# A change to a kernel

A Trainium2 kernel in raw Bass for eight cores. Each change is traced through the code before it is run; then its result is given, and at the end why.

## The inputs

From the reference program:

~~~python
kernel_name = 'mk_seq_postln_d1_jaxref_4096_18357c'
def setup_inputs(seed: int = 0):
    np.random.seed(seed)
    _w = jnp.asarray
    def _L0_attn_setup():
        import jax, jax.numpy as jnp
        import numpy as np
        NUM_HEADS = 32
        NUM_KV_HEADS = 8
        HEAD_DIM = 128
        HIDDEN = 4096
        BLOCK_SIZE = 16
        NUM_BLOCKS = 512
        BLOCKS_PER_REQ = 256
        B, S = (1, 2048)
        ROPE_BASE = 10000.0
        def _rope_cos_sin(seq_len, dim, dtype):
            inv_freq = 1.0 / ROPE_BASE ** (jnp.arange(0, dim, 2, dtype=jnp.float32) / dim)
            t = jnp.arange(seq_len, dtype=jnp.float32)
            freqs = jnp.outer(t, inv_freq)
            emb = jnp.concatenate([freqs, freqs], -1)
            return (jnp.cos(emb).astype(dtype), jnp.sin(emb).astype(dtype))
        def _rotate_half(x):
            d = x.shape[-1] // 2
            return jnp.concatenate([-x[..., d:], x[..., :d]], axis=-1)
        key = jax.random.key(seed)
        ks = jax.random.split(key, 6)
        sc = 0.02
        return {'hidden_states': jax.random.normal(ks[0], (B, S, HIDDEN), jnp.float32), 'k_cache': jax.random.normal(ks[1], (NUM_BLOCKS, NUM_KV_HEADS, BLOCK_SIZE, HEAD_DIM), jnp.float32), 'v_cache': jax.random.normal(ks[2], (NUM_BLOCKS, NUM_KV_HEADS, BLOCK_SIZE, HEAD_DIM), jnp.float32), 'Wq': jax.random.normal(ks[3], (HIDDEN, HIDDEN), jnp.float32) * sc, 'Wo': jax.random.normal(ks[4], (HIDDEN, HIDDEN), jnp.float32) * sc, 'block_table': jax.random.randint(ks[5], (BLOCKS_PER_REQ,), 0, NUM_BLOCKS, jnp.int32)}
    _L0_attn_in = _L0_attn_setup()
    def _L0_ffn_setup():
        import jax, jax.numpy as jnp
        import numpy as np
        UNITS = 4096
        INPUT_SIZE = 4096
        COMPRESSED = INPUT_SIZE * UNITS // 8
        key = jax.random.key(seed)
        k1, k2 = jax.random.split(key)
        x = jax.random.normal(k1, (2, 4096, INPUT_SIZE), dtype=jnp.float32)
        kernel = jax.random.randint(k2, (COMPRESSED,), -1, 2, dtype=jnp.int32).astype(jnp.int8)
        return {'x': x, 'kernel': kernel}
    _L0_ffn_in = _L0_ffn_setup()
    _d = {
        "L0_attn_hidden_states": _L0_attn_in["hidden_states"],
        "L0_attn_k_cache": _L0_attn_in["k_cache"],
        "L0_attn_v_cache": _L0_attn_in["v_cache"],
        "L0_attn_Wq": _L0_attn_in["Wq"],
        "L0_attn_Wo": _L0_attn_in["Wo"],
        "L0_attn_block_table": _L0_attn_in["block_table"],
        "L0_ffn_kernel": _L0_ffn_in["kernel"],
    }
    _x0 = _d["L0_attn_hidden_states"]
    _d["L0_attn_hidden_states"] = jax.random.normal(jax.random.fold_in(jax.random.key(seed), 1), (4, 4096, 4096), dtype=_x0.dtype)
    del _x0
    return _d
~~~

## The kernel

This version passes the check below.

~~~python
import contextlib
import numpy as np
import ml_dtypes
import concourse.bass as bass
import concourse.mybir as mybir
from concourse.bass import IndirectOffsetOnAxis
from concourse.bass_utils import run_bass_kernel_spmd
F32 = mybir.dt.float32
BF16 = mybir.dt.bfloat16
I32 = mybir.dt.int32
I8 = mybir.dt.int8
AF = mybir.ActivationFunctionType
ALU = mybir.AluOpType
NCORES = 8
T = 2048
D = 4096
NH = 32
HD = 128
NKV = 8
NBLK, BS, NSEL = 512, 16, 256
HT = T // 2
NSTEP = 16
NU = 32
UNITS = NSTEP * 4 * NU
NROW = T // 128
NOB = 16
SCALE = float(np.float32(1.0) / np.float32(np.sqrt(np.float32(128.0))))
CSHIFT = 10.0
EPS = 1e-5
SEQ = 4096
_NC_CACHE = None
def _host_tables(core):
    inv_freq = (np.float32(1.0) /
                np.power(np.float32(10000.0),
                         np.arange(0, HD, 2, dtype=np.float32) / np.float32(HD)))
    t = np.arange(SEQ, dtype=np.float32)
    freqs = np.outer(t, inv_freq).astype(np.float32)
    emb = np.concatenate([freqs, freqs], -1)
    cos = np.cos(emb).astype(np.float32)
    sin = np.sin(emb).astype(np.float32)
    off = (core % 2) * T
    cosT = np.ascontiguousarray(cos[off:off + T].T)
    sinT = np.ascontiguousarray(sin[off:off + T].T)
    sinT[64:] = -sinT[64:]
    return cosT.astype(ml_dtypes.bfloat16), sinT.astype(ml_dtypes.bfloat16)
def _staged_order():
    pro = ([("x", i) for i in range(4)] + [("wq", 0)] + [("x", i) for i in range(4, 8)]
           + [("k", 0), ("wq", 1), ("wq", 2)])
    heads = [[] for _ in range(64)]
    heads[0] = [("wq", 3), ("wq", 4)]
    heads[1] = [("k", 1), ("wq", 5)]
    heads[2] = [("wq", 6), ("wq", 7)]
    heads[3] = [("wq", 8), ("wq", 9)]
    for hd in range(4, 27):
        if hd % 4 == 1:
            heads[hd].append(("k", hd // 4 + 1))
            continue
        if hd % 4 == 2:
            heads[hd].append(("wq", hd + 5))
        if hd + 6 < 32:
            heads[hd].append(("wq", hd + 6))
    heads[28] = [("x", 8), ("x", 9)]
    heads[29] = [("x", 10), ("x", 11), ("x", 12)]
    heads[30] = [("x", 13), ("x", 14), ("x", 15), ("k", 8)]
    for hd in range(32, 64):
        heads[hd].append(("wo", hd - 32))
        if hd % 4 == 1 and hd // 4 + 1 < NSTEP:
            heads[hd].append(("k", hd // 4 + 1))
    return pro, heads
PRO, HEADS = _staged_order()
ITEM = {it: k for k, it in enumerate(PRO + [it for one in HEADS for it in one])}
STAGED = {}
_seen = [0, 0]
for _it, _k in ITEM.items():
    _seen[_k % 2] += 32 if _it[0] == "k" else 16
    STAGED[_it] = _seen[_k % 2]
TURNED = PRO[:10]
def _moved(it):
    k = ITEM[it]
    return 16 * (k // 2 + 1 - len(TURNED) // 2)
def _turned(k):
    return ("v_t", "a_t")[k % 2], k // 2 + 1
def _proj(u):
    if u >= 0 and u % NU == 1:
        u += 1
    if u < NU:
        return 64 + 6 * max(0, u - 15)
    if u < 992:
        return min(2048, 96 + 2 * (u + 1) + min(96, max(0, u - 31)))
    if u < 1024:
        return 2048 + 3 * (u - 991)
    return min(4096, 2144 + 2 * (u - 1023))
ROTATE = {}
for _u in range(UNITS):
    for _t in range(_proj(_u - 1) // 32, _proj(_u) // 32):
        ROTATE.setdefault(_u + 1, []).append(_t)
NV = 16
def _added(u):
    hd, j = divmod(u, NU)
    return NV * hd + max(1, j // 2)
def _sum_bank(hd, half):
    if hd == 63:
        return 7 - half
    return 7 - (_proj((hd + 1) * NU + (9, 11)[half] - 1) // 32) % 2
START = (0, 0, 2, 4, 16, 18, 22, 24, 32, 34, 38, 40, 48, 50, 54, 56)
NPOS = START[-1] + NOB
TILES = [(q, row) for q in range(NPOS) for row in range(NROW) if START[row] <= q < START[row] + NOB]
LAST = [TILES.index((START[row] + NOB - 1, row)) for row in range(NROW)]
PASSED = [0]
for _q in range(NPOS):
    PASSED.append(PASSED[-1] + sum(q == _q for q, _ in TILES))
BEHIND = {"first": 0, "fold": 2, "ffn0": 6, "add0": 7, "ffn1": 8, "add1": 9, "second": 11}
STAGES = {}
_at = -6
for _row in range(NROW):
    _at = max(LAST[_row], _at + 6)
    for _name, _d in BEHIND.items():
        STAGES.setdefault(_at + _d, []).append((_name, _row))
NTILE = max(STAGES) + 1
MOMENTS = {}
for _w in range(NTILE):
    for _name, _row in STAGES.get(_w, ()):
        if _name in ("first", "add1"):
            MOMENTS[_name, _row] = len(MOMENTS) + 1
def _quarter(m, k):
    kind, i = TURNED[k // 4]
    c = k % 4 * 8
    if kind == "x":
        return m.xT.rearrange("p (c t) -> p c t", t=HT)[:, c:c + 8, i * 128:(i + 1) * 128]
    to = m.wqT[0] if kind == "wq" else m.K[0]
    return to.rearrange("p (c o) -> p c o", o=128)[:, c:c + 8, :]
class _Mem:
    pass
SEMS = (
    "d_const", "d_id", "d_stg0", "d_stg1", "d_tr0", "d_tr1", "d_v0", "d_v1", "d_cs",
    "d_wst0", "d_wst1", "d_wl0", "d_wl1", "d_wos", "d_wb0", "d_wb1", "d_cx0", "d_cx1",
    "d_ct0", "d_ct1", "d_ct2", "d_ct3", "d_ct4", "d_z0", "d_z1", "d_z2", "d_z3", "d_z4", "d_z5",
    "d_xs", "d_y0", "d_y1", "d_y2", "d_y3", "d_y4", "d_y5", "d_fk",
    "d_r0", "d_r1", "d_r2", "d_r3",
    "p_t", "p_a", "p_s", "p_ctx", "p_sum", "p_w", "p_f",
    "a_t", "a_e", "a_cx", "a_sr", "a_std",
    "v_idx", "v_t", "v_ro", "v_q", "v_acc", "v_rec", "v_cx", "v_w", "v_l", "v_mv", "v_fold", "v_f",
    "v_y",
)
def sync_program(e, m):
    def slot(it):
        return m.stg[ITEM[it] % 2]
    def transpose(it, out):
        e.wait_ge(m.d_stg[ITEM[it] % 2], STAGED[it])
        e.dma_start(out=out, in_=slot(it), transpose=True).then_inc(m.d_tr[ITEM[it] % 2], 16)
    def x_block(i):
        if i == 8:
            e.wait_ge(m.p_a, 64)
        o = (i % 8) * 128
        transpose(("x", i), m.xT.rearrange("p (c t) -> p c t", t=HT)[:, :, o:o + 128])
    def wq_block(n):
        if n >= 2:
            e.wait_ge(m.p_a, 2 * n - 2)
            e.wait_ge(m.d_wst[n % 2], 16 * min(n // 2, 16))
        if n < 32:
            transpose(("wq", n), m.wqT[n % 2].rearrange("p (c o) -> p c o", o=128))
        else:
            e.dma_start(out=m.wqT[n % 2], in_=m.wqTs[n - 32, :, :]).then_inc(m.d_wl[n % 2], 16)
    def wq_store(n):
        if n:
            e.wait_ge(m.d_tr[ITEM["wq", n] % 2], _moved(("wq", n)))
        e.dma_start(out=m.wqTs[n, :, :], in_=m.wqT[n % 2]).then_inc(m.d_wst[n % 2], 16)
    def k_block(s):
        if s >= 2:
            e.wait_ge(m.p_s, 128 * (s - 1))
        transpose(("k", s), m.K[s % 2].rearrange("p (c q) -> p c q", q=128))
    def wo_block(i):
        if i:
            e.wait_ge(m.d_wos, 16 * i)
        transpose(("wo", i), m.wor.rearrange("p (c o) -> p c o", o=128))
    def wo_store(i):
        e.wait_ge(m.d_tr[ITEM["wo", i] % 2], _moved(("wo", i)))
        e.dma_start(out=m.woTs[i, :, :], in_=m.wor).then_inc(m.d_wos, 16)
    def cx_store(hd):
        s, h = divmod(hd, 4)
        head = (s % 8) * 4 + h
        t0 = (s // 8) * HT
        e.wait_ge(m.v_cx, hd + 1)
        e.dma_start(out=m.ctx_s[head, :, t0:t0 + HT], in_=m.ctxn[hd % 2]
                    ).then_inc(m.d_cx[hd % 2], 16)
    def tables(half):
        if half:
            e.wait_ge(m.v_ro, 64)
        t0 = half * HT
        e.dma_start(out=m.cos, in_=m.cos_in[:, t0:t0 + HT]).then_inc(m.d_cs, 16)
        e.dma_start(out=m.sin, in_=m.sin_in[:, t0:t0 + HT]).then_inc(m.d_cs, 16)
    def wo_load(q):
        if q < 2:
            e.wait_ge(m.p_a, 128)
        else:
            e.wait_ge(m.p_w, PASSED[q - 1])
        if q < NOB:
            e.wait_ge(m.d_wos, 16 * (2 * q + 2))
        b = q % NOB
        for h in range(2):
            e.dma_start(out=m.woT[q % 2][:, h * 4096:(h + 1) * 4096],
                        in_=m.woTs[2 * b + h, :, :]).then_inc(m.d_wb[q % 2], 16)
    def cx_load(row):
        if row == 4:
            e.wait_ge(m.p_s, UNITS)
        elif row > 4:
            e.wait_ge(m.p_w, LAST[row - 5] + 1)
        for k in range(2):
            e.wait_ge(m.d_cx[k], 16 * (16 if row < 8 else 32))
        e.dma_start(out=m.ctxT[row % 5].rearrange("p (h t) -> p h t", t=128),
                    in_=m.ctx_s[:, :, row * 128:(row + 1) * 128].rearrange("h d t -> d h t")
                    ).then_inc(m.d_ct[row % 5], 16)
    e.dma_start(out=m.ident, in_=m.ident_c).then_inc(m.d_id, 16)
    e.dma_start(out=m.idx[:, :], in_=m.bt_in.rearrange("(b p) -> p b", p=128),
                allow_slow_non_contiguous=True).then_inc(m.d_const, 16)
    e.dma_start(out=m.ones[:, :], in_=m.ones_c).then_inc(m.d_const, 16)
    e.dma_start(out=m.konst[:, :], in_=m.konst_c).then_inc(m.d_const, 16)
    tables(0)
    wq_block(1)
    e.wait_ge(m.a_t, 2 * 5)
    e.wait_ge(m.v_t, 2 * 5)
    wq_store(0)
    wq_block(2)
    wq_store(1)
    wq_store(2)
    for hd in range(64):
        if hd < 28 and hd != 2:
            n = hd + 3 if hd == 0 else hd + 3 if hd == 1 else hd + 4
            wq_block(n)
            wq_store(n)
        if hd == 2:
            wq_block(5)
            wq_store(5)
        if hd in (28, 29):
            wq_block(hd + 4)
        if hd == 32:
            wq_block(34)
        if hd == 29:
            for i in range(8, 11):
                x_block(i)
            tables(1)
        if hd == 30:
            x_block(12)
            x_block(13)
        if hd:
            cx_store(hd - 1)
        if hd == 2:
            wq_block(6)
            wq_store(6)
        if hd == 29:
            x_block(11)
        if hd == 30:
            x_block(14)
            x_block(15)
        if 32 <= hd < 61:
            wq_block(hd + 3)
        if hd == 30:
            k_block(8)
        elif hd % 4 == 1 and hd // 4 + 1 < NSTEP and hd != 29:
            k_block(hd // 4 + 1)
        if hd >= 32:
            if hd > 32:
                wo_store(hd - 33)
            wo_block(hd - 32)
        if hd == 62:
            wo_load(0)
            wo_load(1)
            for row in range(4):
                cx_load(row)
    wo_store(31)
    wo_load(2)
    wo_load(3)
    cx_store(63)
    cx_load(4)
    for q in range(2, NPOS):
        if q + 2 < NPOS:
            wo_load(q + 2)
        for row in range(NROW - 5):
            if START[row] + NOB == q + 1:
                cx_load(row + 5)
def gpsimd_program(e, m):
    def stage(it):
        k = ITEM[it]
        kind, i = it
        if k >= 12:
            e.wait_ge(m.d_tr[k % 2], 16 * (k // 2 - 5))
        elif k >= 2:
            e.wait_ge(m.p_t, 4 * (k - 1))
        if kind != "k":
            src = {"x": m.x_in, "wq": m.wq_in, "wo": m.wo_in}[kind]
            e.dma_start(out=m.stg[k % 2], in_=src[i * 128:(i + 1) * 128, :]
                        ).then_inc(m.d_stg[k % 2], 16)
            return
        hk = i % NKV
        if i == 0:
            e.wait_ge(m.v_idx, 16)
        for b in range(2):
            e.indirect_dma_start(m.stg[k % 2][:, b * 2048:(b + 1) * 2048], None,
                                 m.kc_in.rearrange("b h r d -> (b h) (r d)"),
                                 IndirectOffsetOnAxis(m.idxh[:, b * 8 + hk:b * 8 + hk + 1], 0)
                                 ).then_inc(m.d_stg[k % 2], 16)
        if i >= 2:
            e.wait_ge(m.p_ctx, 128 * (i - 1))
        for b in range(2):
            e.indirect_dma_start(m.V[i % 2][:, b * 2048:(b + 1) * 2048], None,
                                 m.vc_in.rearrange("b h r d -> (b h) (r d)"),
                                 IndirectOffsetOnAxis(m.idxh[:, b * 8 + hk:b * 8 + hk + 1], 0)
                                 ).then_inc(m.d_v[i % 2], 16)
    def x_load(row):
        e.dma_start(out=m.z[row % 6], in_=m.x_in[row * 128:(row + 1) * 128, :]
                    ).then_inc(m.d_z[row % 6], 16)
    def fw_load(c):
        e.dma_start(out=m.fw[c], in_=m.fk_in[c * 128:(c + 1) * 128, :]).then_inc(m.d_fk, 16)
    def y_store(row):
        e.wait_ge(m.v_y, row + 1)
        e.dma_start(out=m.y_out[row * 128:(row + 1) * 128, :], in_=m.z[row % 6]
                    ).then_inc(m.d_y[row % 6], 16)
    e.wait_ge(m.d_id, 16)
    for it in PRO:
        stage(it)
    for one in HEADS:
        for it in one:
            stage(it)
    e.wait_ge(m.p_a, 128)
    x_load(0)
    for k in range(2):
        e.wait_ge(m.d_tr[k], 16 * ((len(ITEM) + 1 - k) // 2 - 5))
    x_load(1)
    e.wait_ge(m.p_ctx, UNITS)
    e.wait_ge(m.v_acc, NV * 64)
    x_load(2)
    e.wait_ge(m.p_sum, 128)
    x_load(3)
    e.wait_ge(m.d_wos, 16 * 32)
    for c in range(4):
        e.wait_ge(m.p_w, 8 + 4 * c)
        fw_load(c)
    e.wait_ge(m.v_cx, 64)
    for k in range(2):
        e.wait_ge(m.d_cx[k], 16 * 32)
    for row in (4, 5):
        e.wait_ge(m.p_w, 8 * row - 8)
        x_load(row)
    for row in range(NROW):
        y_store(row)
        if row + 6 < NROW:
            e.wait_ge(m.d_y[row % 6], 16 * (row // 6 + 1))
            x_load(row + 6)
    for k in range(6):
        e.wait_ge(m.d_y[k], 16 * ((NROW + 5 - k) // 6))
def tensor_program(e, m):
    PA = m.PA
    in_bank = {6: None, 7: None}
    sums_in = {6: 0, 7: 0}
    sums = 0
    def bank(b, n=512):
        return PA[:, b * 512:b * 512 + n]
    def turn(i):
        if i == 0:
            e.wait_ge(m.d_id, 16)
        it = TURNED[i]
        e.wait_ge(m.d_stg[i % 2], STAGED[it])
        for k in range(4 * i, 4 * i + 4):
            if k >= 3:
                taker, count = _turned(k - 3)
                if taker == "v_t":
                    e.wait_ge(m.v_t, count)
                else:
                    e.wait_ge(m.a_t, count)
            for c in range(8):
                o = (k % 4) * 1024 + c * 128
                p = (k % 3) * 1024 + c * 128
                mm = e.matmul(PA[:, p:p + 128], m.stg[i % 2][:, o:o + 128], m.ident,
                              start=True, stop=True)
            mm.then_inc(m.p_t, 1)
    def project(k):
        a, c = divmod(k, 32)
        n, tt = divmod(a, 2)
        b = 6 + a % 2
        if c == 0:
            if tt == 0:
                if n == 0:
                    e.wait_ge(m.v_t, 10)
                    e.wait_ge(m.a_t, 10)
                elif n < 32:
                    e.wait_ge(m.d_tr[ITEM["wq", n] % 2], _moved(("wq", n)))
                else:
                    e.wait_ge(m.d_wl[n % 2], 16 * ((n - 32) // 2 + 1))
            if a == 1:
                e.wait_ge(m.v_t, 18)
                e.wait_ge(m.a_t, 18)
            if n == 32:
                x0 = n // 4 + tt * 4
                for x in range(x0, x0 + 4):
                    e.wait_ge(m.d_tr[ITEM["x", x] % 2], _moved(("x", x)))
            if a >= 2:
                e.wait_ge(m.v_ro, a - 1)
            if sums_in[b]:
                e.wait_ge(m.a_sr, sums_in[b])
            in_bank[b] = a
        mm = e.matmul(bank(b), m.wqT[n % 2][:, c * 128:(c + 1) * 128],
                      m.xT[:, c * HT + tt * 512:c * HT + tt * 512 + 512],
                      start=(c == 0), stop=(c == 31))
        if c == 31:
            mm.then_inc(m.p_a, 1)
    def scores(u):
        s = u // 128
        hd, j = divmod(u, NU)
        if u % 128 == 0:
            if s:
                e.wait_ge(m.d_tr[ITEM["k", s] % 2], _moved(("k", s)))
            else:
                e.wait_ge(m.v_t, 20)
                e.wait_ge(m.a_t, 20)
        if j == 0:
            e.wait_ge(m.v_q, 2 * hd + 2)
        if u >= 2:
            e.wait_ge(m.a_e, u - 1)
        kc = m.K[s % 2][:, j * 128:(j + 1) * 128]
        b = (u % 2) * 2
        q = m.qT[:, (hd % 4) * HT:(hd % 4 + 1) * HT]
        e.matmul(bank(b), kc, q[:, 0:512], start=True, stop=True)
        e.matmul(bank(b + 1), kc, q[:, 512:HT], start=True, stop=True
                 ).then_inc(m.p_s, 1)
    def context(u):
        s = u // 128
        hd, j = divmod(u, NU)
        if u % 128 == 0:
            e.wait_ge(m.d_v[s % 2], 32 * (s // 2 + 1))
        e.wait_ge(m.a_e, u + 1)
        if j == 0 and hd:
            e.wait_ge(m.a_cx, hd)
        vc = m.V[s % 2][:, j * 128:(j + 1) * 128]
        E = m.E[u % 14]
        e.matmul(bank(4), vc, E[:, 0:512], start=(j == 0), stop=(j == 31))
        e.matmul(bank(5), vc, E[:, 512:1024], start=(j == 0), stop=(j == 31)
                 ).then_inc(m.p_ctx, 1)
    def head_sums(hd, half):
        nonlocal sums
        b = _sum_bank(hd, half)
        e.wait_ge(m.v_acc, NV * (hd + 1))
        if in_bank[b] is not None:
            e.wait_ge(m.v_ro, in_bank[b] + 1)
        if sums_in[b]:
            e.wait_ge(m.a_sr, sums_in[b])
        sums += 1
        sums_in[b] = sums
        o = half * 512
        e.matmul(bank(b)[0:1, :], m.ones[:, 0:1], m.acc[:, o:o + 512], start=True, stop=True
                 ).then_inc(m.p_sum, 1)
    def out_tile(w):
        q, row = TILES[w]
        if w == 0:
            e.wait_ge(m.a_e, UNITS)
        if w == PASSED[q]:
            e.wait_ge(m.d_wb[q % 2], 32 * (q // 2 + 1))
        if q == START[row]:
            e.wait_ge(m.d_ct[row % 5], 16 * (row // 5 + 1))
        if w >= 4:
            e.wait_ge(m.v_w, w - 3)
        wo = m.woT[q % 2].rearrange("p (h c o) -> p c h o", h=2, o=128)
        for c in range(NH):
            mm = e.matmul(bank(w % 4, 256), m.ctxT[row % 5][:, c * 128:(c + 1) * 128],
                          wo[:, c, :, :], start=(c == 0), stop=(c == NH - 1))
        mm.then_inc(m.p_w, 1)
    def ffn(row, half):
        if half == 0:
            e.wait_ge(m.d_xs, 16 * (row + 1))
            if row == 0:
                e.wait_ge(m.d_fk, 64)
                e.wait_ge(m.a_cx, 64)
                e.wait_ge(m.a_sr, 128)
        if row or half:
            e.wait_ge(m.v_f, 2 * row + half)
        for ic in range(4):
            for nn in range(4):
                o = half * 2048 + nn * 512
                mm = e.matmul(bank(4 + nn), m.xsT[:, ic * 128:(ic + 1) * 128],
                              m.fw[ic][:, o:o + 512], start=(ic == 0), stop=(ic == 3))
        mm.then_inc(m.p_f, 1)
    for i, it in enumerate(TURNED):
        turn(i)
        if it == ("wq", 0):
            for k in range(32):
                project(k)
        elif it == ("x", 7):
            for k in range(32, 64):
                project(k)
    scores(0)
    for u in range(UNITS):
        hd, j = divmod(u, NU)
        if u + 1 < UNITS:
            scores(u + 1)
        if j == 0 and hd:
            context(u - 1)
        elif j == 2:
            context(u - 2)
            context(u - 1)
        elif j >= 3:
            context(u - 1)
        if hd and j in (9, 11):
            head_sums(hd - 1, j // 11)
        for k in range(_proj(u - 1), _proj(u)):
            project(k)
    context(UNITS - 1)
    head_sums(63, 0)
    head_sums(63, 1)
    for w in range(NTILE):
        if w < len(TILES):
            out_tile(w)
        for name, row in STAGES.get(w, ()):
            if name == "ffn0":
                ffn(row, 0)
            elif name == "ffn1":
                ffn(row, 1)
def scalar_program(e, m):
    PA = m.PA
    def evacuate(hd):
        e.wait_ge(m.p_ctx, NU * (hd + 1))
        if hd:
            e.wait_ge(m.v_cx, hd)
        e.copy(m.cxf, PA[:, 2048:3072]).then_inc(m.a_cx, 1)
    def sums_row(hd, half):
        b = _sum_bank(hd, half)
        e.wait_ge(m.p_sum, 2 * hd + half + 1)
        if hd:
            e.wait_ge(m.v_cx, hd)
        e.copy(m.rcp[0:1, half * 512:(half + 1) * 512], PA[0:1, b * 512:b * 512 + 512]
               ).then_inc(m.a_sr, 1)
    def row_out(hd):
        e.wait_ge(m.a_sr, 2 * hd + 2)
        e.dma_start(out=m.sum_s[hd % 2:hd % 2 + 1, :], in_=m.rcp[0:1, :]).then_inc(m.d_r0, 16)
    def row_in(hd):
        e.wait_ge(m.d_r0, 16 * (hd + 1))
        e.dma_start(out=m.scol[:, :], in_=m.sum_s[hd % 2, :].rearrange("(p i) -> p i", i=8)
                    ).then_inc(m.d_r1, 16)
    def inverse_out(hd):
        e.wait_ge(m.v_rec, hd + 1)
        e.dma_start(out=m.inv_s[hd % 2, :].rearrange("(p i) -> p i", i=8), in_=m.rcol[:, :]
                    ).then_inc(m.d_r2, 16)
    def inverse_in(hd):
        e.wait_ge(m.d_r2, 16 * (hd + 1))
        e.dma_start(out=m.rcp, in_=m.inv_s[hd % 2, :].partition_broadcast(128)
                    ).then_inc(m.d_r3, 16)
    def xs_transpose(row):
        e.wait_ge(m.v_fold, row + 1)
        if row:
            e.wait_ge(m.p_f, 2 * row)
        e.dma_start(out=m.xsT.rearrange("p (c t) -> p c t", t=128), in_=m.xsb, transpose=True
                    ).then_inc(m.d_xs, 16)
    def deviation(k, row):
        mv = m.mv[row % 2]
        e.wait_ge(m.v_mv, k)
        e.activation(mv[:, 2:3], mv[:, 1:2], AF.Sqrt, m.konst[:, 1:2], 1.0).then_inc(m.a_std, 1)
    for k in range(1, 4 * len(TURNED), 2):
        p = (k % 3) * 1024
        e.wait_ge(m.p_t, k + 1)
        e.copy(_quarter(m, k), PA[:, p:p + 1024].rearrange("p (c o) -> p c o", o=128)
               ).then_inc(m.a_t, 1)
    e.wait_ge(m.d_const, 48)
    for u in range(UNITS):
        hd, j = divmod(u, NU)
        e.wait_ge(m.p_s, u + 1)
        if u >= 14:
            e.wait_ge(m.p_ctx, u - 13)
            e.wait_ge(m.v_acc, _added(u - 14))
        b = (u % 2) * 1024
        e.activation(m.E[u % 14], PA[:, b:b + 1024], AF.Exp, m.konst[:, 0:1], SCALE
                     ).then_inc(m.a_e, 1)
        if not hd:
            continue
        if j == 1:
            evacuate(hd - 1)
        if j in (11, 14):
            sums_row(hd - 1, j // 14)
        if j == 15:
            row_out(hd - 1)
        if j == 17:
            row_in(hd - 1)
        if j == 22:
            inverse_out(hd - 1)
        if j == 25:
            inverse_in(hd - 1)
    evacuate(63)
    sums_row(63, 0)
    sums_row(63, 1)
    row_out(63)
    row_in(63)
    inverse_out(63)
    inverse_in(63)
    for (name, row), k in MOMENTS.items():
        deviation(k, row)
        if name == "first":
            xs_transpose(row)
def vector_program(e, m):
    PA = m.PA
    steps = 0
    def rotate(a):
        b = 6 + a % 2
        t0 = (a % 2) * 512
        ps = PA[:, b * 512:b * 512 + 512]
        e.wait_ge(m.d_cs, 32 * (a // 64 + 1))
        e.wait_ge(m.p_a, a + 1)
        if a:
            e.wait_ge(m.v_q, a)
        e.tensor_mul(m.t1[0:64, :], ps[64:128, :], m.sin[64:128, t0:t0 + 512])
        e.tensor_mul(m.t1[64:128, :], ps[0:64, :], m.sin[0:64, t0:t0 + 512])
        e.tensor_mul(m.t2, ps, m.cos[:, t0:t0 + 512]).then_inc(m.v_ro, 1)
        n = a // 2
        o = (n % 4) * HT + t0
        if n >= 4 and t0 == 0:
            e.wait_ge(m.p_s, NU * (n - 3))
        e.wait_ge(m.v_ro, a + 1)
        e.tensor_add(m.qT[:, o:o + 512], m.t1, m.t2).then_inc(m.v_q, 1)
    def add_pair(hd, g):
        E = m.E2[(hd * 16 + g) % 7]
        e.wait_ge(m.a_e, hd * NU + 2 * g + 2)
        if g == 1:
            if hd:
                e.wait_ge(m.v_acc, NV * hd)
            e.tensor_add(m.acc2, m.E2[(hd * 16) % 7], E).then_inc(m.v_acc, 1)
        else:
            e.wait_ge(m.v_acc, NV * hd + g - 1)
            e.tensor_add(m.acc2, m.acc2, E).then_inc(m.v_acc, 1)
    def halves(hd):
        if hd:
            e.wait_ge(m.p_sum, 2 * hd)
        e.wait_ge(m.v_acc, NV * hd + NV - 1)
        e.tensor_add(m.acc, m.acc2[:, 0:1024], m.acc2[:, 1024:2048]).then_inc(m.v_acc, 1)
    def normalize(hd):
        e.wait_ge(m.a_cx, hd + 1)
        e.wait_ge(m.d_r3, 16 * (hd + 1))
        if hd >= 2:
            e.wait_ge(m.d_cx[hd % 2], 16 * (hd // 2))
        e.tensor_mul(m.ctxn[hd % 2], m.cxf, m.rcp).then_inc(m.v_cx, 1)
    def invert(hd):
        e.wait_ge(m.d_r1, 16 * (hd + 1))
        if hd:
            e.wait_ge(m.d_r2, 16 * hd)
        e.reciprocal(m.rcol[:, :], m.scol[:, :]).then_inc(m.v_rec, 1)
    def step():
        nonlocal steps
        steps += 1
        return steps
    def out_tile(w):
        q, row = TILES[w]
        z = m.z[row % 6][:, q % NOB * 256:(q % NOB + 1) * 256]
        e.wait_ge(m.p_w, w + 1)
        if q == START[row]:
            e.wait_ge(m.d_z[row % 6], 16 * (row // 6 + 1))
        e.tensor_add(z, PA[:, (w % 4) * 512:(w % 4) * 512 + 256], z).then_inc(m.v_w, 1)
    def moments(row, c0, c1):
        z, bn = m.z[row % 6], m.bn[row % 2]
        for c in range(c0, c1):
            e.bn_stats(bn[:, 6 * c:6 * c + 6], z[:, c * 512:(c + 1) * 512]).then_inc(m.v_l, 1)
            step()
    def together(row):
        e.wait_ge(m.v_l, steps)
        e.bn_aggr(m.mv[row % 2][:, 0:2], m.bn[row % 2][:, :]).then_inc(m.v_mv, 1)
    def scale_row(row, name, sem):
        mv, z = m.mv[row % 2], m.z[row % 6]
        e.wait_ge(m.a_std, MOMENTS[name, row])
        e.reciprocal(mv[:, 3:4], mv[:, 2:3]).then_inc(m.v_l, 1)
        e.wait_ge(m.v_l, step())
        e.tensor_scalar(z, z, mv[:, 0:1], mv[:, 3:4], op0=ALU.subtract, op1=ALU.mult
                        ).then_inc(sem, 1)
    def fold(row):
        z = m.z[row % 6]
        scale_row(row, "first", m.v_l)
        e.wait_ge(m.v_l, step())
        e.tensor_add(m.f1, z[:, 0:1024], z[:, 1024:2048]).then_inc(m.v_l, 1)
        for o in (2048, 3072):
            e.wait_ge(m.v_l, step())
            e.tensor_add(m.f1, m.f1, z[:, o:o + 1024]).then_inc(m.v_l, 1)
        e.wait_ge(m.v_l, step())
        if row:
            e.wait_ge(m.d_xs, 16 * row)
        e.tensor_add(m.xsb, m.f1[:, 0:512], m.f1[:, 512:1024]).then_inc(m.v_fold, 1)
    def add_ffn(row, half):
        zh = m.z[row % 6][:, half * 2048:(half + 1) * 2048]
        e.wait_ge(m.p_f, 2 * row + half + 1)
        e.tensor_add(zh, PA[:, 2048:4096], zh).then_inc(m.v_f, 1)
        e.wait_ge(m.v_f, 2 * row + half + 1)
        moments(row, 4 * half, 4 * half + 4)
    e.wait_ge(m.d_const, 48)
    for b in range(2):
        for hk in range(NKV):
            e.tensor_scalar(m.idxh[:, b * 8 + hk:b * 8 + hk + 1], m.idx[:, b:b + 1], 8, hk,
                            op0=ALU.mult, op1=ALU.add).then_inc(m.v_idx, 1)
    for k in range(0, 4 * len(TURNED), 2):
        p = (k % 3) * 1024
        e.wait_ge(m.p_t, k + 1)
        e.tensor_copy(_quarter(m, k), PA[:, p:p + 1024].rearrange("p (c o) -> p c o", o=128)
                      ).then_inc(m.v_t, 1)
        if k == 22:
            rotate(0)
        if k == 38:
            rotate(1)
    for u in range(UNITS):
        hd, j = divmod(u, NU)
        if j % 2 and j >= 3:
            add_pair(hd, j // 2)
        if j == 31:
            halves(hd)
        for a in ROTATE.get(u, ()):
            rotate(a)
        if hd and j == 18:
            invert(hd - 1)
        if hd and j == 27:
            normalize(hd - 1)
    invert(63)
    normalize(63)
    for w in range(NTILE):
        if w < len(TILES):
            out_tile(w)
        for name, row in STAGES.get(w, ()):
            if name == "first":
                e.wait_ge(m.v_w, LAST[row] + 1)
                moments(row, 0, 8)
                together(row)
            elif name == "fold":
                fold(row)
            elif name == "add0":
                add_ffn(row, 0)
            elif name == "add1":
                add_ffn(row, 1)
                together(row)
            elif name == "second":
                scale_row(row, "add1", m.v_y)
def build_nc():
    nc = bass.Bass("TRN2", target_bir_lowering=False)
    m = _Mem()
    def dram(name, shape, dtype, kind="Internal"):
        return nc.dram_tensor(name, shape, dtype, kind=kind).ap()
    m.x_in = dram("x_in", [T, D], F32, "ExternalInput")
    m.wq_in = dram("wq_in", [D, D], F32, "ExternalInput")
    m.wo_in = dram("wo_in", [D, D], F32, "ExternalInput")
    m.kc_in = dram("kc_in", [NBLK, NKV, BS, HD], F32, "ExternalInput")
    m.vc_in = dram("vc_in", [NBLK, NKV, BS, HD], F32, "ExternalInput")
    m.bt_in = dram("bt_in", [NSEL], I32, "ExternalInput")
    m.fk_in = dram("fk_in", [512, D], I8, "ExternalInput")
    m.cos_in = dram("cos_in", [HD, T], BF16, "ExternalInput")
    m.sin_in = dram("sin_in", [HD, T], BF16, "ExternalInput")
    m.y_out = dram("y_out", [T, D], F32, "ExternalOutput")
    m.wqTs = dram("wqT_s", [32, 128, 4096], BF16)
    m.woTs = dram("woT_s", [32, 128, 4096], BF16)
    m.ctx_s = dram("ctx_s", [NH, HD, T], BF16)
    m.sum_s = dram("sum_s", [2, HT], F32)
    m.inv_s = dram("inv_s", [2, HT], F32)
    m.ones_c = nc.inline_tensor(np.ones((128, 1), dtype=np.float32), name="ones_c").ap()
    m.ident_c = nc.inline_tensor(np.eye(128, dtype=np.float32).astype(ml_dtypes.bfloat16),
                                 name="ident_c").ap()
    m.konst_c = nc.inline_tensor(
        np.tile(np.array([[-CSHIFT, EPS, 0.0, 0.0]], dtype=np.float32), (128, 1)),
        name="konst_c").ap()
    base = (nc.sbuf_base + 63) // 64 * 64
    def at(name, off, cols, dtype):
        return nc.alloc_sbuf_tensor_at(name, [128, cols], dtype, offset=base + off)[:, :]
    m.xT = at("xT", 0, 32768, BF16)
    m.qT = at("qT", 65536, 4096, BF16)
    m.E2 = [at(f"E{k}", 73728 + 4096 * k if k < 6 else 176128, 2048, BF16) for k in range(7)]
    m.E = [m.E2[k // 2][:, k % 2 * 1024:(k % 2 + 1) * 1024] for k in range(14)]
    m.ident = at("ident", 73728, 128, BF16)
    m.K = [at(f"K{k}", 98304 + 8192 * k, 4096, BF16) for k in range(2)]
    m.V = [at(f"V{k}", 114688 + 8192 * k, 4096, BF16) for k in range(2)]
    m.wqT = [at(f"wqT{k}", 131072 + 8192 * k, 4096, BF16) for k in range(2)]
    m.stg = [at(f"stg{k}", 147456 + 8192 * k, 4096, BF16) for k in range(2)]
    m.acc2 = at("acc2", 163840, 2048, F32)
    m.acc = at("acc", 172032, 1024, F32)
    m.rcp = at("rcp", 180224, 1024, F32)
    m.cxf = at("cxf", 184320, 1024, F32)
    m.ctxn = [at(f"ctxn{k}", 188416 + 2048 * k, 1024, BF16) for k in range(2)]
    m.t1 = at("ta", 192512, 512, F32)
    m.t2 = at("tb", 194560, 512, F32)
    m.cos = at("cos", 196608, 1024, BF16)
    m.sin = at("sin", 198656, 1024, BF16)
    m.wor = at("wor", 200704, 4096, BF16)
    m.woT = [at(f"woT{k}", 16384 * k, 8192, BF16) for k in range(2)]
    m.ctxT = [at(f"ctxT{k}", 32768 + 8192 * k, 4096, BF16) for k in range(5)]
    m.z = [at(f"z{k}", o, 4096, F32)
           for k, o in enumerate((131072, 147456, 73728, 163840, 180224, 90112))]
    m.fw = [at(f"fw{k}", o, 4096, BF16) for k, o in enumerate((106496, 114688, 122880, 196608))]
    m.f1 = at("fold", 204800, 1024, F32)
    m.xsb = at("xsb", 208896, 512, BF16)
    m.xsT = at("xsT", 209920, 512, BF16)
    m.idx = nc.alloc_sbuf_tensor_at("idx", [128, 2], I32, offset=base + 210944)
    m.idxh = nc.alloc_sbuf_tensor_at("idxh", [128, 16], I32, offset=base + 211008)
    m.ones = nc.alloc_sbuf_tensor_at("ones", [128, 1], F32, offset=base + 211072)
    m.konst = nc.alloc_sbuf_tensor_at("konst", [128, 4], F32, offset=base + 211136)
    m.scol = nc.alloc_sbuf_tensor_at("scol", [128, 8], F32, offset=base + 211200)
    m.rcol = nc.alloc_sbuf_tensor_at("rcol", [128, 8], F32, offset=base + 211232)
    m.mv = [nc.alloc_sbuf_tensor_at(f"mv{k}", [128, 8], F32, offset=base + 211264 + 32 * k)
            for k in range(2)]
    m.bn = [nc.alloc_sbuf_tensor_at(f"bn{k}", [128, 48], F32, offset=base + 211328 + 192 * k)
            for k in range(2)]
    m.PA = nc.alloc_psum_tensor("PA", [128, 4096], F32)
    with contextlib.ExitStack() as es:
        s = {name: es.enter_context(nc.semaphore(name)) for name in SEMS}
        m.d_const, m.d_cs, m.d_wos, m.d_fk = s["d_const"], s["d_cs"], s["d_wos"], s["d_fk"]
        m.d_stg = [s["d_stg0"], s["d_stg1"]]
        m.d_tr = [s["d_tr0"], s["d_tr1"]]
        m.d_v = [s["d_v0"], s["d_v1"]]
        m.d_wst = [s["d_wst0"], s["d_wst1"]]
        m.d_wl = [s["d_wl0"], s["d_wl1"]]
        m.d_wb = [s["d_wb0"], s["d_wb1"]]
        m.d_cx = [s["d_cx0"], s["d_cx1"]]
        m.d_ct = [s["d_ct0"], s["d_ct1"], s["d_ct2"], s["d_ct3"], s["d_ct4"]]
        m.d_z = [s["d_z0"], s["d_z1"], s["d_z2"], s["d_z3"], s["d_z4"], s["d_z5"]]
        m.d_y = [s["d_y0"], s["d_y1"], s["d_y2"], s["d_y3"], s["d_y4"], s["d_y5"]]
        m.d_xs = s["d_xs"]
        m.d_r0, m.d_r1, m.d_r2, m.d_r3 = s["d_r0"], s["d_r1"], s["d_r2"], s["d_r3"]
        m.p_a, m.p_s, m.p_ctx = s["p_a"], s["p_s"], s["p_ctx"]
        m.p_sum, m.p_w, m.p_f = s["p_sum"], s["p_w"], s["p_f"]
        m.a_e, m.a_cx, m.a_sr, m.a_std = s["a_e"], s["a_cx"], s["a_sr"], s["a_std"]
        m.v_idx, m.v_ro, m.v_q, m.v_acc = s["v_idx"], s["v_ro"], s["v_q"], s["v_acc"]
        m.v_rec, m.v_cx, m.v_w, m.v_l = s["v_rec"], s["v_cx"], s["v_w"], s["v_l"]
        m.v_mv, m.v_fold, m.v_f, m.v_y = s["v_mv"], s["v_fold"], s["v_f"], s["v_y"]
        m.d_id = s["d_id"]
        m.p_t, m.a_t, m.v_t = s["p_t"], s["a_t"], s["v_t"]
        with nc.Block() as block:
            @block.sync
            def _(e):
                sync_program(e, m)
            @block.gpsimd
            def _(e):
                gpsimd_program(e, m)
            @block.tensor
            def _(e):
                tensor_program(e, m)
            @block.vector
            def _(e):
                vector_program(e, m)
            @block.scalar
            def _(e):
                scalar_program(e, m)
    return nc
def _get_nc():
    global _NC_CACHE
    if _NC_CACHE is None:
        _NC_CACHE = build_nc()
    return _NC_CACHE
def kernel(L0_attn_hidden_states, L0_attn_k_cache, L0_attn_v_cache,
           L0_attn_Wq, L0_attn_Wo, L0_attn_block_table, L0_ffn_kernel):
    x = np.ascontiguousarray(np.asarray(L0_attn_hidden_states, dtype=np.float32)
                             .reshape(16384, D))
    wq = np.ascontiguousarray(np.asarray(L0_attn_Wq, dtype=np.float32))
    wo = np.ascontiguousarray(np.asarray(L0_attn_Wo, dtype=np.float32))
    kc = np.ascontiguousarray(np.asarray(L0_attn_k_cache, dtype=np.float32))
    vc = np.ascontiguousarray(np.asarray(L0_attn_v_cache, dtype=np.float32))
    bt = np.ascontiguousarray(np.asarray(L0_attn_block_table, dtype=np.int32))
    fk = np.ascontiguousarray(np.asarray(L0_ffn_kernel, dtype=np.int8).reshape(512, D))
    nc = _get_nc()
    in_maps = []
    for c in range(NCORES):
        cosT, sinT = _host_tables(c)
        in_maps.append({
            "x_in": np.ascontiguousarray(x[c * T:(c + 1) * T]),
            "wq_in": wq, "wo_in": wo, "kc_in": kc, "vc_in": vc,
            "bt_in": bt, "fk_in": fk,
            "cos_in": cosT, "sin_in": sinT,
        })
    res = run_bass_kernel_spmd(nc, in_maps, core_ids=list(range(NCORES)))
    out = np.concatenate([np.asarray(r["y_out"]) for r in res.results], axis=0)
    return out.reshape(4, 4096, 4096)
if __name__ == "__main__":
    build_nc()
    print("build ok")
~~~

## The check

Each version is built for the chip and then run in the instruction-level simulator with its race detector on. The run must end, and the outputs must be finite and agree with the reference within bounds. A version can fail by a data race, a semaphore race, a deadlock, NaN or inf, wrong values, a read of memory that it has not written, or a refusal by the build. The simulator fills memory that was never written with NaN and refuses most reads of bytes that still belong to an earlier tile.

## Change 1, to the kernel above

~~~diff
--- before.py
+++ after.py
@@ -105,6 +105,14 @@
 START = (0, 0, 2, 4, 16, 18, 22, 24, 32, 34, 38, 40, 48, 50, 54, 56)
 NPOS = START[-1] + NOB
 TILES = [(q, row) for q in range(NPOS) for row in range(NROW) if START[row] <= q < START[row] + NOB]
+EARLY = 2
+def _early(u):
+    first = UNITS - 28
+    if u < first:
+        return 0
+    return min(64, 2 * (u - first + 1) + max(0, u - first - 15))
+def _tile_bank(w):
+    return 6 + w if w < EARLY else w % 4
 LAST = [TILES.index((START[row] + NOB - 1, row)) for row in range(NROW)]
 PASSED = [0]
 for _q in range(NPOS):
@@ -242,6 +250,12 @@
         if hd == 30:
             x_block(12)
             x_block(13)
+        if hd == 62:
+            wo_store(29)
+            wo_block(30)
+            wo_load(0)
+            cx_load(0)
+            cx_load(1)
         if hd:
             cx_store(hd - 1)
         if hd == 2:
@@ -258,15 +272,14 @@
             k_block(8)
         elif hd % 4 == 1 and hd // 4 + 1 < NSTEP and hd != 29:
             k_block(hd // 4 + 1)
-        if hd >= 32:
+        if hd >= 32 and hd != 62:
             if hd > 32:
                 wo_store(hd - 33)
             wo_block(hd - 32)
         if hd == 62:
-            wo_load(0)
             wo_load(1)
-            for row in range(4):
-                cx_load(row)
+            cx_load(2)
+            cx_load(3)
     wo_store(31)
     wo_load(2)
     wo_load(3)
@@ -443,26 +456,38 @@
             e.wait_ge(m.v_ro, in_bank[b] + 1)
         if sums_in[b]:
             e.wait_ge(m.a_sr, sums_in[b])
+        if hd == 63:
+            e.wait_ge(m.v_w, EARLY)
         sums += 1
         sums_in[b] = sums
         o = half * 512
         e.matmul(bank(b)[0:1, :], m.ones[:, 0:1], m.acc[:, o:o + 512], start=True, stop=True
                  ).then_inc(m.p_sum, 1)
+    def out_mm(k):
+        w, c = divmod(k, NH)
+        q, row = TILES[w]
+        b = _tile_bank(w)
+        if c == 0:
+            if w == EARLY:
+                e.wait_ge(m.a_e, UNITS)
+            if w == PASSED[q]:
+                e.wait_ge(m.d_wb[q % 2], 32 * (q // 2 + 1))
+            if q == START[row]:
+                e.wait_ge(m.d_ct[row % 5], 16 * (row // 5 + 1))
+            if w < EARLY:
+                e.wait_ge(m.v_ro, in_bank[b] + 1)
+                if sums_in[b]:
+                    e.wait_ge(m.a_sr, sums_in[b])
+            elif w >= EARLY + 4:
+                e.wait_ge(m.v_w, w - 3)
+        wo = m.woT[q % 2].rearrange("p (h c o) -> p c h o", h=2, o=128)
+        mm = e.matmul(bank(b, 256), m.ctxT[row % 5][:, c * 128:(c + 1) * 128],
+                      wo[:, c, :, :], start=(c == 0), stop=(c == NH - 1))
+        if c == NH - 1:
+            mm.then_inc(m.p_w, 1)
     def out_tile(w):
-        q, row = TILES[w]
-        if w == 0:
-            e.wait_ge(m.a_e, UNITS)
-        if w == PASSED[q]:
-            e.wait_ge(m.d_wb[q % 2], 32 * (q // 2 + 1))
-        if q == START[row]:
-            e.wait_ge(m.d_ct[row % 5], 16 * (row // 5 + 1))
-        if w >= 4:
-            e.wait_ge(m.v_w, w - 3)
-        wo = m.woT[q % 2].rearrange("p (h c o) -> p c h o", h=2, o=128)
-        for c in range(NH):
-            mm = e.matmul(bank(w % 4, 256), m.ctxT[row % 5][:, c * 128:(c + 1) * 128],
-                          wo[:, c, :, :], start=(c == 0), stop=(c == NH - 1))
-        mm.then_inc(m.p_w, 1)
+        for k in range(w * NH, (w + 1) * NH):
+            out_mm(k)
     def ffn(row, half):
         if half == 0:
             e.wait_ge(m.d_xs, 16 * (row + 1))
@@ -502,12 +527,15 @@
             head_sums(hd - 1, j // 11)
         for k in range(_proj(u - 1), _proj(u)):
             project(k)
+        for k in range(_early(u - 1), _early(u)):
+            out_mm(k)
     context(UNITS - 1)
-    head_sums(63, 0)
-    head_sums(63, 1)
-    for w in range(NTILE):
+    for w in range(EARLY, NTILE):
         if w < len(TILES):
             out_tile(w)
+        if w == 4:
+            head_sums(63, 0)
+            head_sums(63, 1)
         for name, row in STAGES.get(w, ()):
             if name == "ffn0":
                 ffn(row, 0)
@@ -644,11 +672,12 @@
         return steps
     def out_tile(w):
         q, row = TILES[w]
+        b = _tile_bank(w)
         z = m.z[row % 6][:, q % NOB * 256:(q % NOB + 1) * 256]
         e.wait_ge(m.p_w, w + 1)
         if q == START[row]:
             e.wait_ge(m.d_z[row % 6], 16 * (row // 6 + 1))
-        e.tensor_add(z, PA[:, (w % 4) * 512:(w % 4) * 512 + 256], z).then_inc(m.v_w, 1)
+        e.tensor_add(z, PA[:, b * 512:b * 512 + 256], z).then_inc(m.v_w, 1)
     def moments(row, c0, c1):
         z, bn = m.z[row % 6], m.bn[row % 2]
         for c in range(c0, c1):
@@ -708,11 +737,13 @@
             invert(hd - 1)
         if hd and j == 27:
             normalize(hd - 1)
-    invert(63)
-    normalize(63)
     for w in range(NTILE):
         if w < len(TILES):
             out_tile(w)
+        if w == 7:
+            invert(63)
+        if w == 12:
+            normalize(63)
         for name, row in STAGES.get(w, ()):
             if name == "first":
                 e.wait_ge(m.v_w, LAST[row] + 1)
~~~

### Trace

1. The diff, hunk by hunk.
 - Constants: `EARLY = 2`, `_early(u)` spreads 64 matmuls over the last 28 units, and `_tile_bank(w)` puts tiles 0 and 1 in banks 6 and 7.
 - Sync, hd 62: `wo_store(29)`, `wo_block(30)`, `wo_load(0)`, `cx_load(0)` and `cx_load(1)` move ahead of `cx_store(61)`; `wo_load(1)`, `cx_load(2)` and `cx_load(3)` stay after it.
 - Tensor: `head_sums(63, ·)` waits `v_w` >= 2. `out_tile` becomes `out_mm(k)` with new waits.
 - Tensor loop: the early `out_mm` calls are added; the final loop starts at w = 2, and `head_sums(63, ·)` follows tile 4.
 - Vector: `out_tile` reads the new bank. `invert(63)` moves behind tile 7 and `normalize(63)` behind tile 12.

2. Tile numbers by hand. START is 0, 0, 2, 4, 16, ... so q = 0 and q = 1 have 2 tiles each, q = 2 and q = 3 have 3 each, and q = 4 has 4. PASSED = 0, 2, 4, 7, 10, 14. Tile 0 is (0,0), tile 1 (0,1), tile 2 (1,0), tile 4 (2,0), tile 6 (2,2), tile 7 (3,0), tile 10 (4,0), tile 13 (4,3).

3. `_early`: first = 2020 (hd 63, j 4). `_early(2019)` = 0, `_early(2020)` = 2, `_early(2035)` = 32, `_early(2036)` = 35, `_early(2046)` = 64 (54 + 11 capped), `_early(2047)` = 64. All 64 matmuls are issued, with tile 0 in u 2020 to 2035 and tile 1 from u 2036.

4. Does an early tile meet a projection or sum in bank 6 or 7? `_proj` reaches 4096 at u = 1999. The last projections are a = 126 in bank 6 and a = 127 in bank 7, and the waits are `v_ro` 127 and 128. Sums of head 61 use `_proj(1992)` = 4082 and `_proj(1994)` = 4086, both giving bank 6; tile 0 waits for `a_sr` = 124. Sums of head 62 give 128 % 2 = 0, so both use bank 7 at u = 2025 and 2027, before tile 1 starts. Tile 1 waits for `a_sr` = 126, which `sums_row(62, 1)` gives at j = 14. Closed by `e.wait_ge(m.a_sr, sums_in[b])`.

5. Do the head 63 sums overwrite tiles 0 and 1? They use banks 7 and 6 and wait `v_w` >= 2. Vector reaches tiles 0 and 1 once `d_z[0]` and `d_z[1]` have arrived. `x_load(1)` waits for all transposes, `wo` 31 being the last, and none of those needs p_sum 127. That wait can be met.

6. Banks 0 to 3: tile 2 waits `a_e` = UNITS, so every score has been read. Tiles 2, 3, 4, 5 take banks 2, 3, 0, 1. Tile 6 takes bank 2 again and waits `v_w` >= 3, which is tile 2 read. The condition `w >= EARLY + 4` fits.

7. Early operands. `wo_load(0)` writes bytes 0 to 16384 of the old `xT` after `p_a` >= 128. `cx_load(0)` and `cx_load(1)` follow on the same sequencer and write 32768 to 49152, also old `xT`. They wait for `d_cx` >= 256 on both semaphores, which covers the 32 first-half heads. `wo_load(0)` needs `d_wos` >= 32. Nothing ahead of it in sync needs head 63: `cx_store(60)` needs `normalize(60)`, in head 61. Tile 0 at u = 2020 therefore gets `d_wb[0]` = 32 and `d_ct[0]` = 16.

8. The sync tail next. `wo_store(31)`, then `wo_load(2)` with `p_w` >= 2, then `wo_load(3)` with `p_w` >= 4. Tile 4 needs `d_wb[0]` >= 64 from `wo_load(2)`, and tile 7 needs `d_wb[1]` >= 64 from `wo_load(3)`. Both arrive without head 63's context. Head 63's sums after tile 4 are thus issued.

9. Does scalar deliver the reciprocal chain? `evacuate(63)` waits p_ctx 2048 and `v_cx` 63, and `sums_row(63, ·)` waits p_sum 127 and 128. `row_out` and `row_in` raise `d_r1` to 1024. Vector, after `out_tile(7)`, runs `invert(63)`; `inverse_out` and `inverse_in` then bring `d_r3` to 1024. Tile 6 needs `d_z[2]`, and `x_load(2)` waits p_ctx 2048 and `v_acc` 1024, both reached. This part proceeds.

10. Can vector reach w = 12? The printed order is `out_tile(w)` first, then `if w == 12: normalize(63)`. So `v_cx` = 64 needs `out_tile(12)` on vector, which waits `e.wait_ge(m.p_w, w + 1)`, that is `p_w` >= 13.

11. Can tensor give `p_w` 13? Tile 10 is PASSED[4], q = 4: `e.wait_ge(m.d_wb[q % 2], 32 * (q // 2 + 1))` is `d_wb[0]` >= 96. Only q = 0, 2 and 4 loads raise it that far, 32 each, so `wo_load(4)` must have run.

12. Where is `wo_load(4)`? The unchanged tail of sync reads `wo_load(3)`, `cx_store(63)`, `cx_load(4)`, then the loop whose first trip, q = 2, calls `wo_load(q + 2)`. `cx_store(63)` begins with `e.wait_ge(m.v_cx, hd + 1)`, that is `v_cx` >= 64, and a wait on this program stops everything behind it.

13. The cycle: sync stands at `v_cx` >= 64 with `wo_load(4)` behind it. Tensor stands before tile 10 with `d_wb[0]` = 64 and `p_w` = 10. Vector finishes tiles 0 to 9 and stands at `out_tile(10)` with `p_w` >= 11, while `normalize(63)` lies behind tile 12. Could another queue raise one of these? `v_cx` is raised only by `normalize`, `d_wb` only by `wo_load`, and `p_w` only by `out_mm`. No. Before the change `normalize(63)` ran ahead of vector's tile loop, so sync was released. `invert(63)` at w = 7 is inside the reachable range; the position 12 is not, since the last reachable tile is 9.

14. Could something earlier fail first? `x_load(3)` writes the bytes of `acc2`, `acc` and E6 and waits for p_sum 128, which still follows the last read of `acc`. `x_load(4)` waits `v_cx` 64 and never starts. `rcp` is written by `inverse_in(63)` after `v_rec` 64, and `row_out` has read it by then, through `d_r0` and `d_r1`. Nothing unordered appears before the stop.

15. Weighing: the bank and buffer reuse of the early tiles is ordered. The ring of sync, tensor and vector at tile 10 does not depend on timing and is met on every schedule. The forecast is a hang.

Verdict before the run: it deadlocks (chance of passing: 2 in 100).

### Result

The version deadlocked.

~~~text
DeadlockException: Deadlock detected!
simulate(): machine quiescent with 5 timeline(s) still parked — deadlock:
  Core 0: PE waits for SP, SP waits for DVE, DVE waits for PE.
  Core 0: PE is stuck at I-19524 (EventSemaphore, just before kernel.py:484): d_wb0 (Sem114) is 64 and must be >= 96. SP I-779 (DMACopy, kernel.py:209) would add 16, but comes 8 instructions after I-771, where SP is stuck; 67 more instructions would add to it.
  Core 0: SP is stuck at I-771 (EventSemaphore, just before kernel.py:192): v_cx (Sem159) is 63 and must be >= 64. DVE I-32970 (TensorTensor, kernel.py:663) would add 1, but comes 9 instructions after I-32961, where DVE is stuck.
  Core 0: DVE is stuck at I-32961 (EventSemaphore, just before kernel.py:680): p_w (Sem146) is 10 and must be >= 11. PE I-19557 (Matmult, kernel.py:484) would add 1, but comes 33 instructions after I-19524, where PE is stuck; 245 more instructions would add to it.
  Core 0: PL is stuck at I-1370 (EventSemaphore, just before kernel.py:326): p_w (Sem146) is 10 and must be >= 12. PE I-19557 (Matmult, kernel.py:484) would add 1, but comes 33 instructions after I-19524, where PE is stuck; 245 more instructions would add to it.
  Core 0: ACT is stuck at I-43465 (EventSemaphore, just before kernel.py:582): v_mv (Sem162) is 0 and must be >= 1. DVE I-33066 (BNStatsAggregate, kernel.py:688) would add 1, but comes 105 instructions after I-32961, where DVE is stuck; 31 more instructions would add to it.
~~~

## Trying a fix

Steps 10 to 13 found it: PE's `d_wb0` 64 of 96, SP's `v_cx` 63 of 64 and DVE's `p_w` 10 of 11 form that ring. Line `if w == 12:` set it off. `normalize(63)` must come before vector's tile 10; tile 9 keeps the deferral.

~~~diff
--- before.py
+++ after.py
@@ -743,5 +743,5 @@
         if w == 7:
             invert(63)
-        if w == 12:
+        if w == 9:
             normalize(63)
         for name, row in STAGES.get(w, ()):
~~~

Vector stood at tile 10, so `invert(63)` had run, and scalar stood at `v_mv`, so `inverse_in(63)` was issued. After tile 9 `normalize(63)` can raise `v_cx` to 64; `cx_store(63)`, `cx_load(4)` and `wo_load(4)`, which needs `p_w` 7, follow. The risk is a race hidden behind the stop, chiefly at `x_load(4)` over `rcp`, `cxf` and `ctxn`; its waits on `v_cx` 64 and `d_cx` 512 still order it. A pass is expected. Chance of passing: 93 in 100.

The patched version passed the check.

The run confirms the forecast: with `normalize(63)` behind tile 9 the ring is gone and nothing hidden behind it failed (not run on a chip). It cures the fault and adds no wait; it gives up three tiles of the deferral. "`normalize(63)` must come before vector's tile 10" holds only while `cx_store(63)` stands in front of `wo_load(4)`; moving that store and `cx_load(4)` later in the sync tail is another place to mend, unproven here.

## Why change 1 failed

The rule comes from the code and the message: a queue stopped at a wait issues nothing behind it, so what raises the count may not depend on anything that the queue still holds back. In the first kernel `normalize(63)` ran before vector's tile loop, which made the same sync order safe. The ring depends on no timing, so a chip would hang too (not run).

The trace in hindsight. The forecast of a hang was right, and steps 10 to 13 decided it; the message bears them out. Step 14 leaves out that Pool parks before it reaches the `v_cx` wait for `x_load(4)`: its own stop is in front of `fw_load(1)`. The patched version keeps the early tiles in banks 6 and 7 and passes, so the simulator found no race in the reuse that steps 4 to 7 closed.

To carry over. When a producer is moved behind item n of a loop on one queue, find the wait on it in every other queue and list what that queue issues behind the wait; if item n or an earlier one needs any of that, directly or through another queue, the queues form a ring.
